# A change to a kernel

A Trainium2 kernel in Tile for eight cores. Each change is traced through the code before it is run; then its result is given, and at the end why.

## The inputs

From the reference program:

~~~python
kernel_name = 'mk_adaln_d1_jaxref_r8_3d26af'
~~~

The reference program's inputs, by name, type and shape, before any split over the cores:

~~~text
L0_attn_x: bfloat16 [32, 256, 128]
L0_attn_wq: bfloat16 [128, 8, 128]
L0_attn_wk: bfloat16 [128, 8, 128]
L0_attn_wv: bfloat16 [128, 8, 128]
L0_attn_wo: bfloat16 [8, 128, 128]
L0_ffn_Wr: bfloat16 [128, 8]
L0_ffn_br: bfloat16 [8]
L0_ffn_W1: bfloat16 [8, 128, 512]
L0_ffn_b1: bfloat16 [8, 512]
L0_ffn_W2: bfloat16 [8, 512, 128]
L0_ffn_b2: bfloat16 [8, 128]
L0_c: bfloat16 [32, 128]
L0_wmod: bfloat16 [128, 768]
~~~

## The kernel

This version passes the check below. Lines that stand in the diff are not repeated here, as marked.

~~~python
import numpy as np
import ml_dtypes
import concourse.bass as bass
from concourse import mybir
BF = mybir.dt.bfloat16
F32 = mybir.dt.float32
ACT = mybir.ActivationFunctionType
ALU = mybir.AluOpType
AX = mybir.AxisListType
NB = 4
H = 8
EPS_LN = 1e-5
EPS_QK = 128 * 1e-6
SQ_POOL = 2
RM_POOL = 2
def input_shard_spec():
    ax = ("core_a", "core_b", "hbm")
    return {"L0_attn_x": (ax, None, None), "L0_c": (ax, None)}
def P8(h):
    return 512 * (h % 2) + 128 * (h // 2)
def P4(h):
    return 512 * (h % 2) + 256 * (h // 2 % 2)
def _consts():
    pos = np.arange(256, dtype=np.float64)[None, :]
    freq = 1250.0 ** (-np.arange(64, dtype=np.float64) / 64)[:, None]
    rad = pos * freq
    cos = np.tile(np.cos(rad), (2, 1))
    sin = np.tile(np.sin(rad), (2, 1))
    ident = np.eye(128)
    i = np.arange(128)
    neg = np.where(i[None, :] > i[:, None], -1e30, 0.0)
    half = np.zeros((128, 2))
    half[:64, 0] = 1
    half[64:, 1] = 1
    ones = np.ones((128, 128))
    big = np.concatenate([cos, sin, ident, neg, ones, half], axis=1)
    sel = np.zeros((8, 8, 128))
    for h in range(8):
        sel[h, h, :] = 1
    sel16 = np.zeros((16, 8, 128))
    for k in range(8):
        for a in range(2):
            sel16[2 * k + a, k, 64 * a : 64 * a + 64] = 1
    both = np.zeros((16, 2048))
    both[:8, :1024] = sel.reshape(8, 1024)
    both[:, 1024:] = sel16.reshape(16, 1024)
    return big.astype(ml_dtypes.bfloat16), both.astype(ml_dtypes.bfloat16)
def kernel(tc, ins, outs):
    nc = tc.nc
    x_d, c_d = ins["L0_attn_x"], ins["L0_c"]
    out_d = outs[0]
    big_np, sel_np = _consts()
    big_d = nc.inline_tensor(big_np, name="k_big")
    sel_d = nc.inline_tensor(sel_np, name="k_sel")
    CW = big_np.shape[1]
    from contextlib import ExitStack
    with ExitStack() as es:
# ... lines 58 to 94 stand in the diff
        w2_d = ins["L0_ffn_W2"][:, :, :].rearrange("e (t p) c -> p (e t) c", p=128)
        for g in range(2):
            nc.sync.dma_start(out=w1[:, 4 * g : 4 * g + 4, :], in_=w1_d[:, 4 * g : 4 * g + 4, :])
            nc.sync.dma_start(out=w2[:, 16 * g : 16 * g + 16, :], in_=w2_d[:, 16 * g : 16 * g + 16, :])
        cos = big[:, 0:256]
        sin = big[:, 256:512]
        ident = big[:, 512:640]
# ... lines 102 to 167 stand in the diff
            i = nc.scalar.activation(*args, **kw)
            phase["insts"].append(i.ins)
            if phase["gate"] is not None:
                tc.add_manual_dep(i.ins, phase["gate"].name, NS, reason="table phase")
            return i
        def table_phase(name):
            g = nc.scalar.preload_act_table_set(name)
            for i in phase["insts"]:
                tc.add_manual_dep(g.ins, i.name, NS, reason="table phase")
            if phase["gate"] is not None:
                tc.add_manual_dep(g.ins, phase["gate"].name, NS, reason="table phase")
            phase["gate"], phase["insts"] = g.ins, []
        def norm_stats(src, n, name):
            st = wp.tile([128, n, 6], F32, name=name + "_st")
            ag = wp.tile([128, n, 2], F32, name=name + "_ag")
            for t in range(n):
                nc.vector.bn_stats(st[:, t, :], src(t))
                nc.vector.bn_aggr(ag[:, t, :], st[:, t, :])
            ln = wp.tile([128, n], F32, name=name + "_ln")
            rs = wp.tile([128, n], F32, name=name + "_rs")
# ... lines 188 to 202 stand in the diff
            xe = wp.tile([128, n], F32, name="nw_x")
            nc.vector.tensor_scalar_add(xe[:], src, EPS_QK)
            hb = wp.tile([128, n], I32, name="nw_h")
            nc.vector.tensor_scalar(hb[:], xe[:].bitcast(I32), 1, None, op0=ALU.logical_shift_right)
            y = wp.tile([128, n], F32, name="nw_y")
            nc.vector.tensor_scalar(y[:].bitcast(I32), hb[:], -1.0, float(0x5F3759DF), op0=ALU.mult, op1=ALU.add)
            t = wp.tile([128, n], F32, name="nw_t")
            for k in range(2):
                nc.vector.tensor_tensor(t[:], y[:], y[:], op=ALU.mult)
                nc.vector.scalar_tensor_tensor(t[:], xe[:], -0.5, t[:], op0=ALU.mult, op1=ALU.mult)
                nc.vector.scalar_tensor_tensor(dst if k == 1 else y[:], t[:], 1.5, y[:], op0=ALU.add, op1=ALU.mult)
        x1 = cp.tile([128, 8, 128], F32, name="x1")
        h2T = cp.tile([128, 4, 256], BF, name="h2T")
        wgt = cp.tile([128, 8, 8], F32, name="wgt")
        wgtT = cp.tile([8, 8, 128], BF, name="wgtT")
# ... lines 218 to 234 stand in the diff
                        )
                    nc.scalar.copy(raw[:, s].rearrange("p e t -> p (e t)"), pq[:])
                if p < SQ_POOL:
# ... lines 238 to 243 stand in the diff
                        for e in range(2):
# ... lines 245 to 384 stand in the diff
            bc = lambda a: a.to_broadcast([128, 2, 8])
            fl = lambda a: a[:].rearrange("p t e -> p (t e)")
            ex = wp.tile([128, 2, 8], F32, name="ex")
            nc.vector.tensor_tensor(ex[:], lg[:], bc(top[:, :, 0:1]), op=ALU.subtract)
# ... lines 389 to 400 stand in the diff
            nc.vector.reciprocal(sm2[:], sm2[:])
            wslc = wgt[:, 2 * b : 2 * b + 2, :]
# ... lines 403 to 445 stand in the diff
            with tc.collective(replica_groups=[list(range(8))], shared_outs=[dst], sems=1) as cc:
                (recv,) = cc.sems
                inc = cc.remote_dma_broadcast_einops(dst, ob[:].rearrange("p t c -> p (t c)"), remote_sem=recv, repeat="R p f -> S p R f")
                cc.wait_inc(recv, inc, acquire=[dst])
# ... lines 450 to 470 stand in the diff
~~~

## The check

Each version is built for the chip and then run in the instruction-level simulator with its race detector on. The run must end, and the outputs must be finite and agree with the reference within bounds. A version can fail by a data race, a semaphore race, a deadlock, NaN or inf, wrong values, a read of memory that it has not written, or a refusal by the build. The simulator fills memory that was never written with NaN and refuses most reads of bytes that still belong to an earlier tile. Tile gives a tile its slot at its first write; tiles of one tag take their slots in the order in which the code first writes them, while other ready work may be reordered; a deadlock over slots is found when the kernel is built. The race detector takes semaphore waits and drains, with what follows from them, as order. Queue order serves between TensorE's matmuls and transposes, except in the row-tile case below; on another engine it does not order a compute instruction's write after an earlier compute instruction's read, whatever the distance. It also counts as data races, when nothing orders them, two engines on one PSUM bank and 32-partition quadrant, reads included; two matmuls from different row tiles of one tiling mode into one bank and quadrant; and two Pool instructions in which different Q7 cores both read or both write the same 16 partitions, the cores being counted from each operand's start partition. A wait on an engine's compute instruction covers its earlier compute instructions. Most reads of SBUF or PSUM bytes last written under another tensor's name are refused, padding included.

## Change 1, to the kernel above

~~~diff
--- before.py
+++ after.py
@@ -58,37 +58,38 @@
         cp = es.enter_context(tc.sbuf_pool(name="const", bufs=1))
         wp = es.enter_context(tc.sbuf_pool(name="work", bufs=2))
         pp = es.enter_context(tc.psum_pool(name="ps", bufs=1))
-        def ps_big(name, dt=F32):
-            return pp.tile([128, 1024 if dt == F32 else 2048], dt, name=name, tag="big", bufs=2)
-        def ps_small(name, dt=F32):
-            return pp.tile([128, 512 if dt == F32 else 1024], dt, name=name, tag="small", bufs=3)
-        x_sb = cp.tile([128, 8, 128], BF, name="x_sb")
-        nc.sync.dma_start(out=x_sb[:], in_=x_d[:, :, :].rearrange("b (t p) c -> p (b t) c", p=128))
+        def ps(tag, name, dt=F32):
+            w = 1024 if tag == "big" else 512
+            return pp.tile([128, w if dt == F32 else 2 * w], dt, name=name, tag=tag, bufs={"big": 2, "sa": 2, "ssq": 1, "sm": 1}[tag])
         c_sb = cp.tile([4, 128], BF, name="c_sb")
-        nc.scalar.dma_start(out=c_sb[:], in_=c_d[:, :])
+        nc.sync.dma_start(out=c_sb[:], in_=c_d[:, :])
         big = cp.tile([128, CW], BF, name="big")
         nc.scalar.dma_start(out=big[:], in_=big_d[:, :])
+        x_sb = cp.tile([128, 8, 128], BF, name="x_sb")
+        xs = x_d[:, :, :].rearrange("b (t p) c -> p (b t) c", p=128)
+        nc.sync.dma_start(out=x_sb[:, 0:4, :], in_=xs[:, 0:4, :])
         wmod = cp.tile([128, 768], BF, name="wmod")
         nc.sync.dma_start(out=wmod[:], in_=ins["L0_wmod"][:, :])
-        wraw = wp.tile([128, 2, 1024], BF, name="wraw", tag="hid")
-        nc.scalar.dma_start(out=wraw[:, 0, :], in_=ins["L0_attn_wq"][:, :, :].rearrange("m h d -> m (h d)"))
-        nc.sync.dma_start(out=wraw[:, 1, :], in_=ins["L0_attn_wk"][:, :, :].rearrange("m h d -> m (h d)"))
+        wraw = wp.tile([128, 2, 1024], BF, name="wraw", tag="hid", bufs=3)
+        nc.sync.dma_start(out=wraw[:, 0, :], in_=ins["L0_attn_wq"][:, :, :].rearrange("m h d -> m (h d)"))
+        nc.scalar.dma_start(out=wraw[:, 1, :], in_=ins["L0_attn_wk"][:, :, :].rearrange("m h d -> m (h d)"))
+        nc.sync.dma_start(out=x_sb[:, 4:8, :], in_=xs[:, 4:8, :])
         wv = cp.tile([128, 1024], BF, name="wv")
-        nc.scalar.dma_start(out=wv[:], in_=ins["L0_attn_wv"][:, :, :].rearrange("m h d -> m (h d)"))
+        nc.sync.dma_start(out=wv[:], in_=ins["L0_attn_wv"][:, :, :].rearrange("m h d -> m (h d)"))
         wo = cp.tile([128, 8, 128], BF, name="wo")
         nc.sync.dma_start(out=wo[:], in_=ins["L0_attn_wo"][:, :, :].rearrange("h d m -> d h m"))
         selb = cp.tile([16, 2048], BF, name="selb")
-        nc.scalar.dma_start(out=selb[:], in_=sel_d[:, :])
+        nc.sync.dma_start(out=selb[:], in_=sel_d[:, :])
         sel = selb[0:8, 0:1024]
         sel16 = selb[:, 1024:2048]
+        b1r = cp.tile([32, 128], BF, name="b1r")
+        nc.sync.dma_start(out=b1r[:], in_=ins["L0_ffn_b1"][:, :].rearrange("e (t p) -> (e t) p", p=128))
         wr = cp.tile([128, 8], BF, name="wr")
-        nc.scalar.dma_start(out=wr[:], in_=ins["L0_ffn_Wr"][:, :])
+        nc.sync.dma_start(out=wr[:], in_=ins["L0_ffn_Wr"][:, :])
         br = cp.tile([1, 8], BF, name="br")
-        nc.scalar.dma_start(out=br[:], in_=ins["L0_ffn_br"][None, :])
-        b1r = cp.tile([32, 128], BF, name="b1r")
-        nc.scalar.dma_start(out=b1r[:], in_=ins["L0_ffn_b1"][:, :].rearrange("e (t p) -> (e t) p", p=128))
+        nc.sync.dma_start(out=br[:], in_=ins["L0_ffn_br"][None, :])
         b2 = cp.tile([8, 128], BF, name="b2")
-        nc.scalar.dma_start(out=b2[:], in_=ins["L0_ffn_b2"][:, :])
+        nc.sync.dma_start(out=b2[:], in_=ins["L0_ffn_b2"][:, :])
         w1 = cp.tile([128, 8, 512], BF, name="w1")
         w2 = cp.tile([128, 32, 128], BF, name="w2")
         w1_d = ins["L0_ffn_W1"][:, :, :].rearrange("e c f -> c e f")
@@ -102,66 +103,79 @@
         neg = big[:, 640:768]
         ones = big[:, 768:896]
         half = big[:, 896:898]
+        eps_ln = cp.tile([128, 1], F32, name="eps_ln")
+        nc.vector.memset(eps_ln[:], EPS_LN)
+        eps_qk = cp.tile([128, 1], F32, name="eps_qk")
+        nc.vector.memset(eps_qk[:], EPS_QK)
         th = cp.tile([4, 128], F32, name="th")
         nc.scalar.activation(th[:], c_sb[:], ACT.Tanh, scale=0.5)
         sil = cp.tile([4, 128], F32, name="sil")
         nc.vector.tensor_scalar(sil[:], th[:], 1.0, 0.5, op0=ALU.add, op1=ALU.mult)
         silb = cp.tile([4, 128], BF, name="silb")
         nc.vector.tensor_tensor(silb[:], sil[:], c_sb[:], op=ALU.mult)
-        psc = ps_small("psc", BF)
+        psc = ps("sm", "psc", BF)
         nc.tensor.transpose(psc[:, 0:4], silb[:], ident[0:4, 0:4])
         sT = cp.tile([128, 4], BF, name="sT")
         nc.vector.tensor_copy(sT[:], psc[:, 0:4])
-        psm = ps_small("psm")
+        psm = ps("sm", "psm")
         for j in range(6):
             nc.tensor.matmul(psm[:, 4 * j : 4 * j + 4], lhsT=wmod[:, 128 * j : 128 * j + 128], rhs=sT[:], start=True, stop=True)
         modT = cp.tile([128, 6, 4], F32, name="modT")
         nc.vector.tensor_copy(modT[:].rearrange("p a b -> p (a b)"), psm[:, 0:24])
         for j in (1, 4):
             nc.vector.tensor_scalar_add(modT[:, j, :], modT[:, j, :], 1.0)
-        gate = cp.tile([128, 2, 4, 128], F32, name="gate")
-        psg = ps_big("psg")
-        for g, j in ((0, 2), (1, 5)):
-            for b in range(4):
-                nc.tensor.matmul(
-                    psg[:, g * 512 + b * 128 : g * 512 + b * 128 + 128],
-                    lhsT=sT[:, b : b + 1].to_broadcast([128, 128]),
-                    rhs=wmod[:, 128 * j : 128 * j + 128],
-                    start=True,
-                    stop=True,
-                )
-        gm = wp.tile([128, 1024], F32, name="gm", tag="pt0")
-        gflat = gate[:].rearrange("p g b c -> p (g b c)")
-        gneg = wp.tile([128, 1024], F32, name="gneg", tag="pt0")
-        nc.vector.tensor_scalar_max(gflat, psg[:], 0.25)
-        nc.vector.tensor_scalar_min(gneg[:], psg[:], -0.25)
-        nc.vector.tensor_scalar(gm[:], psg[:], 0.0, None, op0=ALU.is_ge)
-        nc.vector.tensor_tensor(gflat, gflat, gneg[:], op=ALU.subtract)
-        nc.vector.tensor_tensor(gflat, gflat, gm[:], op=ALU.mult)
-        nc.vector.tensor_tensor(gflat, gflat, gneg[:], op=ALU.add)
         wqk = cp.tile([128, 2, 4, 2, 2, 64], BF, name="wqk")
         for s in range(2):
             src = wraw[:, s, :].rearrange("m (p a e f) -> m e p a f", p=4, a=2, e=2)
             for e in range(2):
                 nc.gpsimd.tensor_copy(wqk[:, s, :, e, :, :], src[:, e])
-        psv = ps_small("psv", BF)
-        for h in range(8):
-            nc.tensor.transpose(psv[:, 128 * h : 128 * h + 128], wv[:, 128 * h : 128 * h + 128], ident)
-        wvT = wp.tile([128, 8, 128], BF, name="wvT", tag="ow")
-        nc.vector.tensor_copy(wvT[:].rearrange("p h m -> p (h m)"), psv[:])
-        psw = ps_big("psw")
-        for h in range(8):
-            nc.tensor.matmul(psw[:, 128 * h : 128 * h + 128], lhsT=wvT[:, h, :], rhs=wo[:, h, :], start=True, stop=True)
         wvo = cp.tile([128, 1024], BF, name="wvo")
-        nc.scalar.copy(wvo[:], psw[:])
-        psb = ps_small("psb", BF)
-        nc.tensor.transpose(psb[:, 0:32], b1r[:], ident[0:32, 0:32])
+        gate = cp.tile([128, 2, 4, 128], F32, name="gate")
         b1T = cp.tile([128, 32], F32, name="b1T")
-        nc.vector.tensor_copy(b1T[:], psb[:, 0:32])
-        eps_ln = cp.tile([128, 1], F32, name="eps_ln")
-        nc.vector.memset(eps_ln[:], EPS_LN)
-        eps_qk = cp.tile([128, 1], F32, name="eps_qk")
-        nc.vector.memset(eps_qk[:], EPS_QK)
+        def setup2():
+            psv = ps("sa", "psv", BF)
+            for h in range(8):
+                nc.tensor.transpose(psv[:, 128 * h : 128 * h + 128], wv[:, 128 * h : 128 * h + 128], ident)
+            wvT = wp.tile([128, 8, 128], BF, name="wvT", tag="ow", bufs=3)
+            nc.vector.tensor_copy(wvT[:].rearrange("p h m -> p (h m)"), psv[:])
+            yield
+            psw = ps("big", "psw")
+            for h in range(8):
+                nc.tensor.matmul(psw[:, 128 * h : 128 * h + 128], lhsT=wvT[:, h, :], rhs=wo[:, h, :], start=True, stop=True)
+            nc.scalar.copy(wvo[:], psw[:])
+            yield
+            g = cp.tile([128, 2, 4], F32, name="g_c")
+            gn = cp.tile([128, 2, 4], F32, name="g_n")
+            gm = cp.tile([128, 2, 4], F32, name="g_m")
+            src = modT[:, 2:6:3, :]
+            nc.vector.tensor_scalar_max(g[:], src, 0.25)
+            nc.vector.tensor_scalar_min(gn[:], src, -0.25)
+            nc.vector.tensor_scalar(gm[:], src, 0.0, None, op0=ALU.is_ge)
+            nc.vector.tensor_tensor(g[:], g[:], gn[:], op=ALU.subtract)
+            nc.vector.tensor_tensor(g[:], g[:], gm[:], op=ALU.mult)
+            nc.vector.tensor_tensor(g[:], g[:], gn[:], op=ALU.add)
+            ghi = cp.tile([128, 2, 4], BF, name="g_hi")
+            nc.vector.tensor_copy(ghi[:], g[:])
+            glo = cp.tile([128, 2, 4], BF, name="g_lo")
+            nc.vector.tensor_tensor(glo[:], g[:], ghi[:], op=ALU.subtract)
+            yield
+            psg = ps("big", "psg")
+            for j in range(2):
+                for b in range(4):
+                    for n, part in enumerate((ghi, glo)):
+                        nc.tensor.matmul(
+                            psg[:, j * 512 + b * 128 : j * 512 + b * 128 + 128],
+                            lhsT=part[:, j, b : b + 1].to_broadcast([128, 128]),
+                            rhs=ident,
+                            start=(n == 0),
+                            stop=(n == 1),
+                        )
+            nc.scalar.copy(gate[:].rearrange("p g b c -> p (g b c)"), psg[:])
+            yield
+            psb = ps("sm", "psb", BF)
+            nc.tensor.transpose(psb[:, 0:32], b1r[:], ident[0:32, 0:32])
+            nc.vector.tensor_copy(b1T[:], psb[:, 0:32])
+            yield
         NS = mybir.DependencyInfo(mybir.DependencyClass.NoSync, mybir.DependencyReason.DATA)
         phase = {"gate": None, "insts": []}
         def act_t(*args, **kw):
@@ -188,15 +202,15 @@
             act_t(ln[:], ag[:, :, 1], ACT.Ln, bias=eps_ln[:])
             act_t(rs[:], ln[:], ACT.Exp, scale=-0.5)
             return ag, rs
-        def norm_T(src, ag, rs, t0, b, jscale, jbias, dst, eng):
-            xn = wp.tile([128, 2, 128], BF, name="xn")
-            for t in range(2):
-                eng.tensor_scalar(xn[:, t, :], src(t), ag[:, t0 + t, 0:1], rs[:, t0 + t : t0 + t + 1], op0=ALU.subtract, op1=ALU.mult)
-            ps = ps_small("psT", BF)
-            for t in range(2):
-                nc.tensor.transpose(ps[:, 128 * t : 128 * t + 128], xn[:, t, :], ident)
+        def norm_T(src, ag, rs, t0, b, jscale, jbias, dst, tag, pt):
+            xn = wp.tile([128, 2, 128], BF, name="xn", tag=tag)
+            for t in range(2):
+                nc.vector.tensor_scalar(xn[:, t, :], src(t), ag[:, t0 + t, 0:1], rs[:, t0 + t : t0 + t + 1], op0=ALU.subtract, op1=ALU.mult)
+            pst = ps(pt, "psT", BF)
+            for t in range(2):
+                nc.tensor.transpose(pst[:, 128 * t : 128 * t + 128], xn[:, t, :], ident)
             nc.vector.tensor_scalar(
-                dst, ps[:, 0:256], modT[:, jscale, b : b + 1], modT[:, jbias, b : b + 1], op0=ALU.mult, op1=ALU.add
+                dst, pst[:, 0:256], modT[:, jscale, b : b + 1], modT[:, jbias, b : b + 1], op0=ALU.mult, op1=ALU.add
             )
         def rsqrt_dve(dst, src, n):
             I32 = mybir.dt.int32
@@ -218,17 +232,17 @@
         table_phase("natural_log_exp_and_others")
         ag1, rs1 = norm_stats(lambda t: x_sb[:, t, :], 8, "ln1")
         S = [dict() for _ in range(4)]
-        def stage_a(b):
+        def stage_a1(b):
             hT = wp.tile([128, 256], BF, name="hT", bufs=4)
-            norm_T(lambda t: x_sb[:, 2 * b + t, :], ag1, rs1, 2 * b, b, 1, 0, hT[:], nc.vector)
-            qk = wp.tile([128, 4, 2, 2, 256], BF, name="qk", bufs=4)
-            raws = []
-            ssq = pp.tile([128, 512], F32, name="ssq", tag="ssq", bufs=1)
+            norm_T(lambda t: x_sb[:, 2 * b + t, :], ag1, rs1, 2 * b, b, 1, 0, hT[:], "xa", "sa")
+            yield
+            ssq = ps("ssq", "ssq")
+            rots = []
             for p in range(4):
-                raw = wp.tile([128, 2, 2, 256], BF, name="raw", bufs=8)
+                raw = wp.tile([128, 2, 2, 256], BF, name="raw", bufs=4)
                 sq = wp.tile([128, 2, 2, 256], BF, name="sq", bufs=3)
                 for s in range(2):
-                    pq = ps_small("pq")
+                    pq = ps("sa", "pq")
                     for e in range(2):
                         nc.tensor.matmul(
                             pq[:, e * 256 : e * 256 + 256], lhsT=wqk[:, s, p, e].rearrange("m a f -> m (a f)"), rhs=hT[:], start=True, stop=True
@@ -238,6 +252,17 @@
                     nc.gpsimd.tensor_tensor(sq[:], raw[:], raw[:], op=ALU.mult)
                 else:
                     nc.scalar.activation(sq[:].rearrange("p s e t -> p (s e t)"), raw[:].rearrange("p s e t -> p (s e t)"), ACT.Square)
+                rv = raw[:].rearrange("p s e t -> p (s e) t")
+                cc = wp.tile([128, 4, 256], BF, name="cc")
+                ss = wp.tile([128, 4, 256], BF, name="ss")
+                nc.vector.tensor_tensor(cc[:], rv, cos.unsqueeze(1).to_broadcast([128, 4, 256]), op=ALU.mult)
+                nc.vector.tensor_tensor(ss[:], rv, sin.unsqueeze(1).to_broadcast([128, 4, 256]), op=ALU.mult)
+                rot = wp.tile([128, 2, 2, 256], BF, name="rot", bufs=8)
+                c4 = cc[:].rearrange("p (s e) t -> p s e t", s=2)
+                s4 = ss[:].rearrange("p (s e) t -> p s e t", s=2)
+                nc.vector.tensor_tensor(rot[:, :, 0, :], c4[:, :, 0, :], s4[:, :, 1, :], op=ALU.subtract)
+                nc.vector.tensor_tensor(rot[:, :, 1, :], c4[:, :, 1, :], s4[:, :, 0, :], op=ALU.add)
+                rots.append(rot)
                 for t in range(2):
                     for s in range(2):
                         col = ((t * 2 + s) * 4 + p) * 2
@@ -245,140 +270,110 @@
                             nc.tensor.matmul(
                                 ssq[:, col : col + 2], lhsT=sq[:, s, e, 128 * t : 128 * t + 128], rhs=half, start=(e == 0), stop=(e == 1)
                             )
-                raws.append(raw)
+                yield
+            S[b].update(hT=hT, ssq=ssq, rots=rots)
+        def stage_a2(b, newton=False):
+            hT, ssq, rots = S[b]["hT"], S[b]["ssq"], S[b]["rots"]
+            qk = wp.tile([128, 4, 2, 2, 256], BF, name="qk", bufs=3)
+            v = wp.tile([128, 2, 8, 128], BF, name="v", bufs=3)
+            S[b].update(qk=qk, v=v)
             r = wp.tile([128, 2, 2, 4, 2], BF, name="r")
             rflat = r[:].rearrange("p t s q a -> p (t s q a)")
-            if b < 2:
+            if newton:
+                rsqrt_dve(rflat, ssq[:, 0:32], 32)
+            else:
                 lnr = wp.tile([128, 32], F32, name="lnr")
                 act_t(lnr[:], ssq[:, 0:32], ACT.Ln, bias=eps_qk[:])
                 act_t(rflat, lnr[:], ACT.Exp, scale=-0.5)
-            else:
-                rsqrt_dve(rflat, ssq[:, 0:32], 32)
-            prt = ps_small("prt", BF)
+            def vpart(t):
+                for g in range(2):
+                    pv = ps("sa", "pv")
+                    nc.tensor.matmul(pv[:], lhsT=hT[:, 128 * t : 128 * t + 128], rhs=wvo[:, 512 * g : 512 * g + 512], start=True, stop=True)
+                    nc.scalar.copy(v[:, t, 4 * g : 4 * g + 4].rearrange("p h m -> p (h m)"), pv[:])
+            vpart(0)
+            yield
+            prt = ps("sa", "prt", BF)
             for t in range(2):
                 nc.tensor.transpose(prt[0:16, 128 * t : 128 * t + 128], r[:, t].rearrange("p s q a -> p (s q a)"), ident)
             rT = wp.tile([16, 256], BF, name="rT")
             nc.vector.tensor_copy(rT[:], prt[0:16, 0:256])
+            vpart(1)
+            yield
             for p in range(4):
-                rv = raws[p][:].rearrange("p s e t -> p (s e) t")
-                cc = wp.tile([128, 4, 256], BF, name="cc", bufs=3)
-                ss = wp.tile([128, 4, 256], BF, name="ss", bufs=3)
-                nc.vector.tensor_tensor(cc[:], rv, cos.unsqueeze(1).to_broadcast([128, 4, 256]), op=ALU.mult)
-                nc.vector.tensor_tensor(ss[:], rv, sin.unsqueeze(1).to_broadcast([128, 4, 256]), op=ALU.mult)
-                rot = wp.tile([128, 2, 2, 256], BF, name="rot", bufs=4)
-                c4 = cc[:].rearrange("p (s e) t -> p s e t", s=2)
-                s4 = ss[:].rearrange("p (s e) t -> p s e t", s=2)
-                nc.vector.tensor_tensor(rot[:, :, 0, :], c4[:, :, 0, :], s4[:, :, 1, :], op=ALU.subtract)
-                nc.vector.tensor_tensor(rot[:, :, 1, :], c4[:, :, 1, :], s4[:, :, 0, :], op=ALU.add)
-                prb = ps_small("prb")
+                prb = ps("sa", "prb")
                 for s in range(2):
                     k = s * 4 + p
                     nc.tensor.matmul(prb[:, 256 * s : 256 * s + 256], lhsT=sel16[:, 128 * k : 128 * k + 128], rhs=rT[:], start=True, stop=True)
                 rb = wp.tile([128, 2, 256], BF, name="rb", bufs=4)
                 nc.scalar.copy(rb[:].rearrange("p s t -> p (s t)"), prb[:])
                 eng = nc.gpsimd if p < RM_POOL else nc.vector
-                eng.tensor_tensor(qk[:, p], rot[:], rb[:].unsqueeze(2).to_broadcast([128, 2, 2, 256]), op=ALU.mult)
-            v = wp.tile([128, 2, 8, 128], BF, name="v", bufs=4)
-            for t in range(2):
-                pv = ps_big("pv")
-                for g in range(2):
-                    nc.tensor.matmul(
-                        pv[:, 512 * g : 512 * g + 512], lhsT=hT[:, 128 * t : 128 * t + 128], rhs=wvo[:, 512 * g : 512 * g + 512], start=True, stop=True
-                    )
-                nc.scalar.copy(v[:, t].rearrange("p h m -> p (h m)"), pv[:])
-            S[b].update(qk=qk, v=v)
+                eng.tensor_tensor(qk[:, p], rots[p][:], rb[:].unsqueeze(2).to_broadcast([128, 2, 2, 256]), op=ALU.mult)
+                yield
         def qs(b, h, e, lo, hi):
             a = 64 * (h % 2)
             return S[b]["qk"][a : a + 64, h // 2, 0, e, lo:hi]
         def ks(b, h, e, lo, hi):
             a = 64 * (h % 2)
             return S[b]["qk"][a : a + 64, h // 2, 1, e, lo:hi]
-        def stage_m(b):
-            mx = wp.tile([128, 2, 8], BF, name="mx")
-            u = ps_big("u0")
-            for g in range(2):
-                nc.tensor.matmul(u[:, 512 * g : 512 * g + 512], lhsT=ident, rhs=neg.unsqueeze(1).to_broadcast([128, 4, 128]), start=True, stop=False, skip_group_check=True)
-            for e in range(2):
-                for h in range(8):
-                    nc.tensor.matmul(u[:, P8(h) : P8(h) + 128], lhsT=qs(b, h, e, 0, 128), rhs=ks(b, h, e, 0, 128), start=False, stop=(e == 1), skip_group_check=True)
-            nc.vector.tensor_reduce(mx[:, 0, :].rearrange("p (k a) -> p a k", a=2), u[:].rearrange("p (a k j) -> p a k j", a=2, k=4), axis=AX.X, op=ALU.max, negate=True)
+        def stage_x(b):
+            v = S[b]["v"]
+            pt0 = wp.tile([128, 8, 256], BF, name="pt0")
+            pt1 = wp.tile([128, 8, 128], BF, name="pt1")
             for q in range(2):
-                u = ps_big("u1")
-                for g in range(2):
-                    nc.tensor.matmul(
-                        u[:, 512 * g : 512 * g + 512].rearrange("p (h j) -> p h j", h=2)[:, :, 128:256],
-                        lhsT=ident,
-                        rhs=neg.unsqueeze(1).to_broadcast([128, 2, 128]),
-                        start=True,
-                        stop=False,
-                        skip_group_check=True,
-                    )
+                u = ps("big", "w0")
                 for e in range(2):
                     for i in range(4):
                         h = 4 * q + i
-                        nc.tensor.matmul(u[:, P4(h) : P4(h) + 256], lhsT=qs(b, h, e, 128, 256), rhs=ks(b, h, e, 0, 256), start=False, stop=(e == 1), skip_group_check=True)
-                nc.vector.tensor_reduce(mx[:, 1, 4 * q : 4 * q + 4].rearrange("p (k a) -> p a k", a=2), u[:].rearrange("p (a k j) -> p a k j", a=2, k=2), axis=AX.X, op=ALU.max, negate=True)
-            pm = ps_small("pm", BF)
-            for t in range(2):
-                nc.tensor.transpose(pm[0:8, 128 * t : 128 * t + 128], mx[:, t, :], ident)
-            mT = wp.tile([8, 256], BF, name="mT", bufs=4)
-            nc.vector.tensor_copy(mT[:], pm[0:8, 0:256])
-            S[b]["mT"] = mT
-        def stage_x(b):
-            mT, v = S[b]["mT"], S[b]["v"]
-            pt0 = wp.tile([128, 8, 256], BF, name="pt0")
-            pt1 = wp.tile([128, 8, 128], BF, name="pt1")
-            for q in range(2):
-                u = ps_big("w0")
-                for i in range(4):
-                    h = 4 * q + i
-                    nc.tensor.matmul(u[:, P4(h) : P4(h) + 256], lhsT=sel[:, 128 * h : 128 * h + 128], rhs=mT[:], start=(i < 2), stop=False, skip_group_check=True)
-                for e in range(2):
-                    for i in range(4):
-                        h = 4 * q + i
-                        nc.tensor.matmul(u[:, P4(h) : P4(h) + 256], lhsT=ks(b, h, e, 0, 128), rhs=qs(b, h, e, 0, 256), start=False, stop=(e == 1), skip_group_check=True)
+                        nc.tensor.matmul(u[:, P4(h) : P4(h) + 256], lhsT=ks(b, h, e, 0, 128), rhs=qs(b, h, e, 0, 256), start=(e == 0 and i < 2), stop=(e == 1), skip_group_check=True)
                 act_t(pt0[:, 4 * q : 4 * q + 4, :].rearrange("p (k a) j -> p a k j", a=2), u[:].rearrange("p (a k j) -> p a k j", a=2, k=2), ACT.Exp)
                 nc.gpsimd.affine_select(
                     out=pt0[:, 4 * q : 4 * q + 4, 0:128], in_=pt0[:, 4 * q : 4 * q + 4, 0:128], compare_op=ALU.is_ge, fill=0.0, base=0, pattern=[[0, 4], [1, 128]], channel_multiplier=-1
                 )
-            u = ps_big("w1")
-            for h in range(8):
-                nc.tensor.matmul(u[:, P8(h) : P8(h) + 128], lhsT=sel[:, 128 * h : 128 * h + 128], rhs=mT[:, 128:256], start=(h < 2), stop=False, skip_group_check=True)
+                yield
+            u = ps("big", "w1")
             for e in range(2):
                 for h in range(8):
-                    nc.tensor.matmul(u[:, P8(h) : P8(h) + 128], lhsT=ks(b, h, e, 128, 256), rhs=qs(b, h, e, 128, 256), start=False, stop=(e == 1), skip_group_check=True)
+                    nc.tensor.matmul(u[:, P8(h) : P8(h) + 128], lhsT=ks(b, h, e, 128, 256), rhs=qs(b, h, e, 128, 256), start=(e == 0 and h < 2), stop=(e == 1), skip_group_check=True)
             act_t(pt1[:].rearrange("p (k a) j -> p a k j", a=2), u[:].rearrange("p (a k j) -> p a k j", a=2, k=4), ACT.Exp)
             nc.gpsimd.affine_select(out=pt1[:], in_=pt1[:], compare_op=ALU.is_ge, fill=0.0, base=0, pattern=[[0, 8], [1, 128]], channel_multiplier=-1)
+            yield
+            ows = []
             for t in range(2):
                 js = [(pt0[:, :, 128 * t : 128 * t + 128], 0)] + ([(pt1[:], 1)] if t else [])
-                pl = ps_small("pl")
-                po = ps_big("po")
+                pl = ps("sm", "pl")
+                po = ps("big", "po")
+                for h in range(8):
+                    for n, (pt, jt) in enumerate(js):
+                        nc.tensor.matmul(pl[:, h : h + 1], lhsT=pt[:, h, :], rhs=ones[:, 0:1], start=(n == 0), stop=(n == len(js) - 1))
                 for h in range(8):
                     for n, (pt, jt) in enumerate(js):
                         nc.tensor.matmul(po[:, 128 * h : 128 * h + 128], lhsT=pt[:, h, :], rhs=v[:, jt, h, :], start=(n == 0), stop=(n == len(js) - 1))
-                for h in range(8):
-                    for n, (pt, jt) in enumerate(js):
-                        nc.tensor.matmul(pl[:, h : h + 1], lhsT=pt[:, h, :], rhs=ones[:, 0:1], start=(n == 0), stop=(n == len(js) - 1))
                 rl = wp.tile([128, 8], F32, name="rl")
                 nc.vector.reciprocal(rl[:], pl[:, 0:8])
-                ow = wp.tile([128, 8, 128], BF, name="ow")
+                ow = wp.tile([128, 8, 128], BF, name="ow", bufs=3)
                 nc.vector.tensor_tensor(ow[:], po[:].rearrange("p (h m) -> p h m", h=8), rl[:].unsqueeze(2).to_broadcast([128, 8, 128]), op=ALU.mult)
-                pa = ps_small("pa")
+                ows.append(ow)
+                yield
+            pa = ps("sm", "pa")
+            for t in range(2):
                 for h in range(8):
-                    nc.tensor.matmul(pa[:, 0:128], lhsT=ident, rhs=ow[:, h, :], start=(h == 0), stop=(h == 7))
-                tmp = wp.tile([128, 128], F32, name="atmp")
-                nc.vector.tensor_tensor(tmp[:], pa[:, 0:128], gate[:, 0, b, :], op=ALU.mult)
-                nc.vector.tensor_tensor(x1[:, 2 * b + t, :], tmp[:], x_sb[:, 2 * b + t, :], op=ALU.add)
-        def stage_z(b):
+                    nc.tensor.matmul(pa[:, 128 * t : 128 * t + 128], lhsT=ident, rhs=ows[t][:, h, :], start=(h == 0), stop=(h == 7))
+            tmp = wp.tile([128, 2, 128], F32, name="atmp")
+            nc.vector.tensor_tensor(tmp[:], pa[:, 0:256].rearrange("p (t c) -> p t c", t=2), gate[:, 0, b, :].unsqueeze(1).to_broadcast([128, 2, 128]), op=ALU.mult)
+            nc.vector.tensor_tensor(x1[:, 2 * b : 2 * b + 2, :], tmp[:], x_sb[:, 2 * b : 2 * b + 2, :], op=ALU.add)
+            yield
             src = lambda t: x1[:, 2 * b + t, :]
             ag, rs = norm_stats(src, 2, "ln2")
-            norm_T(src, ag, rs, 0, b, 4, 3, h2T[:, b, :], nc.vector)
-            plg = ps_small("plg")
+            yield
+            norm_T(src, ag, rs, 0, b, 4, 3, h2T[:, b, :], "xz", "sm")
+            yield
+            plg = ps("sm", "plg")
             for t in range(2):
                 nc.tensor.matmul(plg[:, 8 * t : 8 * t + 8], lhsT=h2T[:, b, 128 * t : 128 * t + 128], rhs=wr[:], start=True, stop=False)
                 nc.tensor.matmul(plg[:, 8 * t : 8 * t + 8], lhsT=ones[0:1, :], rhs=br[:], start=False, stop=True)
             lg = wp.tile([128, 2, 8], F32, name="lg")
             nc.vector.tensor_copy(lg[:].rearrange("p t e -> p (t e)"), plg[:, 0:16])
+            yield
             top = wp.tile([128, 2, 8], F32, name="top")
             for t in range(2):
                 nc.vector.max(top[:, t, :], lg[:, t, :])
@@ -389,12 +384,14 @@
             act_t(fl(ex), fl(ex), ACT.Exp)
             mk = wp.tile([128, 2, 8], F32, name="mk")
             nc.vector.tensor_tensor(mk[:], lg[:], bc(top[:, :, 1:2]), op=ALU.is_ge)
+            yield
             sm = wp.tile([128, 2, 1], F32, name="sm")
             nc.vector.tensor_reduce(sm[:].rearrange("p t o -> p (t o)"), ex[:], axis=AX.X, op=ALU.add)
             nc.vector.reciprocal(sm[:], sm[:])
             ex2 = wp.tile([128, 2, 8], F32, name="ex2")
             nc.vector.scalar_tensor_tensor(ex2[:], ex[:], -1.0, bc(sm[:]), op0=ALU.add, op1=ALU.mult)
             act_t(fl(ex2), fl(ex2), ACT.Exp)
+            yield
             nc.vector.tensor_tensor(ex2[:], ex2[:], mk[:], op=ALU.mult)
             sm2 = wp.tile([128, 2, 1], F32, name="sm2")
             nc.vector.tensor_reduce(sm2[:].rearrange("p t o -> p (t o)"), ex2[:], axis=AX.X, op=ALU.add)
@@ -403,43 +400,54 @@
             nc.vector.tensor_tensor(wslc, ex2[:], bc(sm2[:]), op=ALU.mult)
             wb = wp.tile([128, 2, 8], BF, name="wb")
             nc.vector.tensor_copy(wb[:], wslc)
-            pw = ps_small("pw", BF)
+            yield
+            pw = ps("sm", "pw", BF)
             for t in range(2):
                 nc.tensor.transpose(pw[0:8, 128 * t : 128 * t + 128], wb[:, t, :], ident)
             nc.vector.tensor_copy(wgtT[:, 2 * b : 2 * b + 2, :].rearrange("p t k -> p (t k)"), pw[0:8, 0:256])
+            yield
         def ffn(g):
             b0 = 2 * g
-            yw = wp.tile([128, 4, 8, 128], BF, name="yw", bufs=1)
-            for e in range(8):
-                hid = wp.tile([128, 4, 512], BF, name="hid")
-                for f in range(4):
-                    ph = ps_small("ph")
-                    nc.tensor.matmul(
-                        ph[:], lhsT=w1[:, e, 128 * f : 128 * f + 128], rhs=h2T[:, b0 : b0 + 2, :].rearrange("p b t -> p (b t)"), start=True, stop=True
+            pf = ps("ssq", "pf")
+            rhs = h2T[:, b0 : b0 + 2, :].rearrange("p b t -> p (b t)")
+            for k in range(4):
+                nc.tensor.matmul(pf[:, 128 * k : 128 * k + 128], lhsT=wgtT[:, 4 * g + k, :], rhs=b2[:], start=(k == 0), stop=False, skip_group_check=True)
+            prev = None
+            for e in range(9):
+                if e < 8:
+                    hid = wp.tile([128, 4, 512], BF, name="hid", bufs=3)
+                    for f2 in range(2):
+                        ph = ps("big", "ph")
+                        for i in range(2):
+                            f = 2 * f2 + i
+                            nc.tensor.matmul(ph[:, 512 * i : 512 * i + 512], lhsT=w1[:, e, 128 * f : 128 * f + 128], rhs=rhs, start=True, stop=True)
+                            act_t(hid[:, f, :], ph[:, 512 * i : 512 * i + 512], ACT.Gelu, bias=b1T[:, 4 * e + f : 4 * e + f + 1])
+                        if f2 == 0:
+                            yield
+                if prev is not None:
+                    pe, ph_ = prev
+                    py = ps("sa", "py")
+                    for t in range(4):
+                        for f in range(4):
+                            nc.tensor.matmul(py[:, 128 * t : 128 * t + 128], lhsT=ph_[:, f, 128 * t : 128 * t + 128], rhs=w2[:, 4 * pe + f, :], start=(f == 0), stop=(f == 3))
+                    yw = wp.tile([128, 4, 128], BF, name="yw", bufs=3)
+                    nc.vector.tensor_tensor(
+                        yw[:],
+                        py[:].rearrange("p (t c) -> p t c", t=4),
+                        wgt[:, 4 * g : 4 * g + 4, pe : pe + 1].to_broadcast([128, 4, 128]),
+                        op=ALU.mult,
                     )
-                    act_t(hid[:, f, :], ph[:], ACT.Gelu, bias=b1T[:, 4 * e + f : 4 * e + f + 1])
-                py = ps_small("py")
-                for t in range(4):
-                    for f in range(4):
-                        nc.tensor.matmul(py[:, 128 * t : 128 * t + 128], lhsT=hid[:, f, 128 * t : 128 * t + 128], rhs=w2[:, 4 * e + f, :], start=(f == 0), stop=(f == 3))
-                nc.vector.tensor_tensor(
-                    yw[:, :, e, :],
-                    py[:].rearrange("p (t c) -> p t c", t=4),
-                    wgt[:, 4 * g : 4 * g + 4, e : e + 1].to_broadcast([128, 4, 128]),
-                    op=ALU.mult,
-                )
+                    for k in range(4):
+                        nc.tensor.matmul(pf[:, 128 * k : 128 * k + 128], lhsT=ident, rhs=yw[:, k, :], start=False, stop=(pe == 7), skip_group_check=True)
+                prev = (e, hid)
+                yield
             for b in range(2):
                 ob = wp.tile([128, 2, 128], BF, name="ob")
-                for t in range(2):
-                    k = 2 * b + t
-                    pf = ps_small("pf")
-                    for e in range(8):
-                        nc.tensor.matmul(pf[:, 0:128], lhsT=ident, rhs=yw[:, k, e, :], start=(e == 0), stop=False)
-                    nc.tensor.matmul(pf[:, 0:128], lhsT=wgtT[:, 4 * g + k, :], rhs=b2[:], start=False, stop=True)
-                    tmp = wp.tile([128, 128], F32, name="ftmp")
-                    nc.vector.tensor_tensor(tmp[:], pf[:, 0:128], gate[:, 1, b0 + b, :], op=ALU.mult)
-                    nc.vector.tensor_tensor(ob[:, t, :], tmp[:], x1[:, 4 * g + k, :], op=ALU.add)
+                tmp = wp.tile([128, 2, 128], F32, name="ftmp")
+                nc.vector.tensor_tensor(tmp[:], pf[:, 256 * b : 256 * b + 256].rearrange("p (t c) -> p t c", t=2), gate[:, 1, b0 + b, :].unsqueeze(1).to_broadcast([128, 2, 128]), op=ALU.mult)
+                nc.vector.tensor_tensor(ob[:], tmp[:], x1[:, 2 * b0 + 2 * b : 2 * b0 + 2 * b + 2, :], op=ALU.add)
                 send(b0 + b, ob)
+                yield
         every = cp.tile([128, 4, 8, 256], BF, name="every")
         def send(b, ob):
             dst = every[:, b]
@@ -450,21 +458,40 @@
             od = out_d[:, :, :].rearrange("(r b) (t p) c -> b t p r c", r=8, p=128)
             for t in range(2):
                 nc.sync.dma_start(out=od[b, t], in_=every[:, b, :, 128 * t : 128 * t + 128])
-        stage_a(0)
-        stage_a(1)
-        for b in (0, 1):
-            stage_m(b)
-            stage_x(b)
-            stage_z(b)
-        stage_a(2)
-        stage_a(3)
-        stage_m(2)
-        stage_m(3)
+        def merge(*gens):
+            st = [[g, n, 0] for g, n in gens]
+            while st:
+                st.sort(key=lambda r: r[2] / r[1])
+                try:
+                    next(st[0][0])
+                    st[0][2] += 1
+                except StopIteration:
+                    st.pop(0)
+                else:
+                    continue
+        def chain(*gens):
+            for g in gens:
+                yield from g
+        def inter(*gens):
+            st = [[g, n, 0] for g, n in gens]
+            while st:
+                st.sort(key=lambda r: r[2] / r[1])
+                try:
+                    next(st[0][0])
+                except StopIteration:
+                    st.pop(0)
+                    continue
+                st[0][2] += 1
+                yield
+        merge((stage_a1(0), 5), (setup2(), 5))
+        merge((stage_a2(0), 6), (stage_a1(1), 5))
+        merge((stage_x(0), 14), (inter((stage_a2(1), 6), (stage_a1(2), 5)), 11))
+        merge((stage_x(1), 14), (inter((stage_a2(2), 6), (stage_a1(3), 5)), 11))
         table_phase("gelu_and_others")
-        ffn(0)
+        a23 = stage_a2(3, newton=True)
+        next(a23)
+        merge((ffn(0), 20), (a23, 7))
         table_phase("natural_log_exp_and_others")
-        for b in (2, 3):
-            stage_x(b)
-            stage_z(b)
+        merge((stage_x(2), 14), (stage_x(3), 14))
         table_phase("gelu_and_others")
-        ffn(1)
+        merge((ffn(1), 20))
~~~

### Trace

1. The diff, hunk by hunk.
   - Hunk 1: the PSUM helper becomes `ps(tag, ...)` with tags big/sa/ssq/sm. DMA queues and order change, `x_sb` loads in two halves, and `wraw` shares tag `hid` with bufs=3.
   - Hunk 2: the gate, `wvo` and `b1T` setup moves into generator `setup2`. The gate is now built from `modT` as high and low bf16 parts.
   - Hunk 3: `norm_T` takes an SBUF tag and a PSUM tag.
   - Hunks 4–6: `stage_a` splits into `stage_a1` and `stage_a2`. `stage_m` goes, so Exp has no row maximum. `stage_x` absorbs `stage_z`, with yields.
   - Hunks 7–8: more yields in the router. `ffn` pipelines over e and accumulates in one `pf` bank.
   - Hunk 9: merge and inter drive the generators.

2. PSUM space. big is 2 × 4 KiB = 4 banks, sa 2, ssq 1 and sm 1, giving 8 banks of 8. A bf16 tile doubles its element count and keeps its bytes. This fits exactly.

3. SBUF space. Const tiles come to about 67 KB, of which `every` is 16,384 bytes. Large work tags: hid 12,288, qk 24,576, v 12,288, rot 16,384, raw 8,192, pt0 8,192, sq 6,144, ow 6,144, cc+ss 8,192, pt1 4,096, rb 4,096 and a few of 1–3 KB, about 121 KB. Small tiles add about 6 KB. The sum is near 194 KB against about 213 KB usable (208 KiB), with well over 5 KiB spare.

4. Is the new gate the same number? `modT[:, 2:6:3, :]` selects j = 2 and 5, untouched by the +1 on 1 and 4. `(max − min)*ge + min` gives the same selection as before. With `lhsT=part[:, j, b:b+1]` broadcast and `rhs=ident`, out[m,n] = g[n]. The ghi+glo groups run start then stop consecutively, so each later `start` clears only bits of finished columns. Both operands are bf16 in SBUF. Values hold to high-plus-low precision.

5. Does dropping the maximum overflow? `half` sums squares without a mean and EPS_QK is 128·1e-6, so r normalises q and k to at most unit norm. `wqk` is a plain copy and `sel16` holds ones. Logits are therefore within about ±1, and Exp stays near 0.37–2.7. The factor cancels in `rl`. The causal mask remains in `affine_select` with fill 0.0 after Exp. Values hold.

6. Start flags in `w0`. For q=0: h=0 at 0, h=1 at 512, h=2 at 256, h=3 at 768. `start=(e == 0 and i < 2)` starts each bank once; h=2 and h=3 meet cleared bits and overwrite, as the Trainium skill's PSUM page states for a matmul without `first_mm`. e=1 accumulates. `w1` has the same form with h<2. Even heads use rows 0–63 in bank 0 and odd heads rows 64–127 in bank 1, so differing row tiles never share a bank.

7. `pf` start flags. k=0 starts the bank; k=1..3 overwrite onto cleared bits. The yw matmuls then add for pe=0..7. No other start falls in that bank before DVE reads it. The K=8 bias matmuls all start on row 0, and the K=128 ones use the full array. This closes.

8. Single-slot `ssq`: can a later tile be written before the earlier is read in code order? In `merge((stage_a2(0), 6), (stage_a1(1), 5))` the stable sort runs a2(0) first, whose first step reads `ssq[:, 0:32]`; a1(1) allocates only in its second step. `inter` also puts a2 first. For batch 3, `next(a23)` reads ssq before `ffn(0)` writes `pf`. `ffn(1)` follows the reads of `ffn(0)`. No cycle.

9. Does `S[b].update(hT=...)` run, being after the last yield? The next() that raises StopIteration executes it, and merge and inter exhaust every generator. a2(b) starts in a later merge or statement, so the keys exist. `qk` and `v` enter S in the first step of a2(b), which finishes before stage_x(b).

10. Slots across yields. rot has 8: a1(2) reuses batch 0's, finished in a2(0). qk and v have 3: batch 3 takes batch 0's, read by stage_x(0), which is complete. hid has 3 with two live (prev and current). sa and sm tiles are written and consumed within one step.

11. `ow` has bufs=3, while stage_x(2) and stage_x(3) each hold two. Does the fourth deadlock? The sort on ties yields step order x2,x3 | x3,x2 | x2,x3 | x3,x2 | x2,x3 | x3,x2. So the first writes are ow3_0, ow2_0, ow2_1, ow3_1. ow3_1 needs a slot. The next `sm` tile is pa3, after pl3_1 is released by its reciprocal, which needs no ow slot. pa3's t=0 matmuls read only `ows[0]`, i.e. ow3_0, and are ready work. They finish and release ow3_0; ow3_1 is then written, and pa3's t=1 matmuls follow. po3_1 holds a big slot meanwhile, which pa3 does not use. The wait resolves, narrowly.

12. Other two-batch tiles in the last merge: pt0, pt1, lg, ex, mk, ex2 and rl have two slots, one live per generator; xn uses `xz`. None needs a third before release.

13. Table phases. `act_t` covers Ln, Exp and Gelu. a2(3) under the Gelu phase uses `newton=True`, leaving only scalar copies, and the skill's ScalarE page says copy is in every set. Gates depend only on instructions issued earlier, so no cycle.

14. Engine legality and races. DVE products take one PSUM input each (po, pa, py, pf). Pool touches only SBUF, from partition 0. ph puts halves in different banks, so Gelu on half 0 and the matmul of half 1 do not collide. Tile orders the remaining accesses through tile dependencies.

15. First reads. `wvo` is written in setup2 before vpart; `gate` before stage_x(0); `b1T` before ffn; wgtT for batches 0–1 before `ffn(0)`. Both halves of `x_sb` load before `norm_stats` reads eight tiles.

16. Weighing. No fault followed to a failure. The riskiest new access is the fourth `ow` in the merged last stages, closed by `rhs=ows[t][:, h, :]`, whose t=0 matmuls release ow3_0 without needing ow3_1. The forecast is that the version will pass, with slot deadlock as the leading residual risk.

Verdict before the run: it passes the check (chance of passing: 83 in 100).

### Result

The version passed the check.

## Why change 1 passed

A near version deadlocked:

~~~text
concourse.bass_interp.DeadlockException: Deadlock detected!
Tile pl_1651 (needed by I-1653, InstMatmult from kernel.py::347) is waiting for a slot of tag 'sm' of pool 'ps' (bufs=1); all of that tag's slots are held by pl_1629.
Tile po_1710 (needed by I-1727, InstMatmult from kernel.py::350) is waiting for a slot of tag 'big' of pool 'ps' (bufs=2); all of that tag's slots are held by po_1652, po_1673.
If the tiles on a line above must be live at the same time, raise bufs= for their tag or give some of them another tag.
Core 0, ins I-1654, InstMatmult from kernel.py::347 deadlocked waiting for instruction I-1653, InstMatmult from kernel.py::347 to start in instruction I-1654
[cut]
~~~

From that version to this one:

~~~diff
--- before.py
+++ after.py
@@ -338,17 +338,17 @@
             nc.gpsimd.affine_select(out=pt1[:], in_=pt1[:], compare_op=ALU.is_ge, fill=0.0, base=0, pattern=[[0, 8], [1, 128]], channel_multiplier=-1)
             yield
-            pl = ps("sm", "pl")
             ows = []
             for t in range(2):
                 js = [(pt0[:, :, 128 * t : 128 * t + 128], 0)] + ([(pt1[:], 1)] if t else [])
+                pl = ps("sm", "pl")
                 po = ps("big", "po")
                 for h in range(8):
                     for n, (pt, jt) in enumerate(js):
-                        nc.tensor.matmul(pl[:, 8 * t + h : 8 * t + h + 1], lhsT=pt[:, h, :], rhs=ones[:, 0:1], start=(n == 0), stop=(n == len(js) - 1))
+                        nc.tensor.matmul(pl[:, h : h + 1], lhsT=pt[:, h, :], rhs=ones[:, 0:1], start=(n == 0), stop=(n == len(js) - 1))
                 for h in range(8):
                     for n, (pt, jt) in enumerate(js):
                         nc.tensor.matmul(po[:, 128 * h : 128 * h + 128], lhsT=pt[:, h, :], rhs=v[:, jt, h, :], start=(n == 0), stop=(n == len(js) - 1))
                 rl = wp.tile([128, 8], F32, name="rl")
-                nc.vector.reciprocal(rl[:], pl[:, 8 * t : 8 * t + 8])
+                nc.vector.reciprocal(rl[:], pl[:, 0:8])
                 ow = wp.tile([128, 8, 128], BF, name="ow", bufs=3)
                 nc.vector.tensor_tensor(ow[:], po[:].rearrange("p (h m) -> p h m", h=8), rl[:].unsqueeze(2).to_broadcast([128, 8, 128]), op=ALU.mult)
@@ -412,5 +412,5 @@
             rhs = h2T[:, b0 : b0 + 2, :].rearrange("p b t -> p (b t)")
             for k in range(4):
-                nc.tensor.matmul(pf[:, 128 * k : 128 * k + 128], lhsT=wgtT[:, 4 * g + k, :], rhs=b2[:], start=True, stop=False, skip_group_check=True)
+                nc.tensor.matmul(pf[:, 128 * k : 128 * k + 128], lhsT=wgtT[:, 4 * g + k, :], rhs=b2[:], start=(k == 0), stop=False, skip_group_check=True)
             prev = None
             for e in range(9):
~~~

The place most likely to break is the one-slot PSUM tag `sm` while `merge((stage_x(2), 14), (stage_x(3), 14))` alternates the two generators. `pl = ps("sm", "pl")` stands inside `for t in range(2)`, and `nc.vector.reciprocal(rl[:], pl[:, 0:8])` reads it before that step's `yield`. Each `pl` is therefore freed before the other generator's `pl` has to wait on later code.

The near version took one `pl` before the loop. It stayed live across the `yield` after t=0, until the t=1 reciprocal. The message shows the effect: `pl_1651` waits for the `sm` slot held by `pl_1629`, and `po_1710` waits for `big`, held by `po_1652` and `po_1673`.

By the merge order batch 3 takes its fourth step first, so `pl_1629` is batch 3's and `pl_1651` batch 2's. Batch 3's t=1 reciprocal must free the slot, but its `rl` is first written after batch 2's t=0 `rl`, which needs `pl_1651`. That link follows from the code and the rule below; the message, which is cut, does not name `rl`.

The deciding rule is the statement in the check that tiles of one tag are first written in code order, with the code's `"sm": 1`. A deadlock that Tile finds while building gives no program, so nothing reaches a chip.

The second hunk of the repair, `start=(k == 0)` for `pf`, plays no part in the slots. It removes a separate value fault, the one step 7 rules out: with `start=True` for every k, each start clears the bits of the earlier columns, and the first `yw` matmul there would overwrite their bias term.

The trace in hindsight. The forecast was right. Step 10 decided it: "sa and sm tiles are written and consumed within one step". This is exactly what the near version lacked, although the step did not single out `pl`. Recounting gives 8 PSUM banks, the listed large work tiles at 110,592 bytes before the few small ones, and first writes in the order ow3_0, ow2_0, ow2_1, ow3_1. The pass settles the doubt in step 11 about the fourth `ow` with bufs=3, and the dropped row maximum in step 5 for the check's inputs. No step rested on a guess.

To carry over. When generators that share a one-slot PSUM tag are interleaved, check that each tile of the tag is written and last read between two yields; a tile kept live across a yield can block the other generator, whose own work its release may need.
